# Cross-attention followed by a ternary-weight feed-forward layer, with residuals

A Trainium2 kernel in raw Bass, and a series of changes to it. Each change is traced through the code, then its result is given.

The first block runs attention over `NB` batches and the second runs the feed-forward layer over `NT = NB * T` row blocks; the printed counts correspond to `C` = 2, `HC` = 4 and `T` = 2. In each block all five engines call `steps`, a software pipeline in which step `i` works on several batches at different stages, with one-off work hung in by `aside`. Pipelined buffers mostly have two or four slots picked by the step's parity or its value modulo four, and PSUM is cut by hand into banks that several stages share. Within a block, engines and DMAs are ordered against each other by counting semaphores, whose awaited values are mostly computed from the batch number. The first block stores its result in `out`, and the second loads it back into `res`, adds the feed-forward result and stores it again.

## The inputs

The reference program's inputs, by name, type and shape:

~~~text
x: float32 [64, 256, 256]
ctx_768: float32 [64, 120, 192]
L0_xattn_Wq: float32 [256, 256]
L0_xattn_Wk: float32 [192, 256]
L0_xattn_Wv: float32 [192, 256]
L0_xattn_Wo: float32 [256, 256]
L0_xattn_bo: float32 [256]
L0_ffn_ln1_g: float32 [256]
L0_ffn_ln1_b: float32 [256]
L0_ffn_w1: float32 [1024, 256]
L0_ffn_b1: float32 [1024]
L0_ffn_ln2_g: float32 [1024]
L0_ffn_ln2_b: float32 [1024]
L0_ffn_w2: float32 [256, 1024]
L0_ffn_b2: float32 [256]
~~~

## The kernel

This version passes the check below. Parts that the changes do not touch are left out, as marked.

~~~python
from contextlib import ExitStack
import numpy as np
import concourse.bass as bass
from concourse import mybir
P = 128
ALU = mybir.AluOpType
ACT = mybir.ActivationFunctionType
AX = mybir.AxisListType
F32 = mybir.dt.float32
F16 = mybir.dt.float16
BF16 = mybir.dt.bfloat16
HEADS = 8
LN_EPS = 1e-5
QMAX = 127.0
CLIP = 1e-5
MAGIC = 12582912.0
def live(b, n):
    return not isinstance(b, int) or 0 <= b < n
def after(eng, sem, count):
    if not (isinstance(count, int) and count <= 0):
        eng.wait_ge(sem, count)
def steps(eng, first, last, skew_first, skew_last, body, unroll=2, aside={}):
    skew_last -= (skew_last - skew_first) % unroll
    for i in range(first, skew_first):
        body(i, i % unroll)
        if i in aside:
            aside[i]()
    with eng.Fori(skew_first, skew_last - unroll + 1, unroll) as i:
        for n in range(unroll):
            body(i + n, n)
    for i in range(skew_last, last):
        body(i, i % unroll)
        if i in aside:
            aside[i]()
def xattn_ffn(nc, x, ctx_kv, wq, wk, wv, wo, bo, ln1_g, ln1_b, w1, b1, ln2_g, ln2_b, w2, b2, out):
    NB, ROWS, D = x.shape
    _, KV, DC = ctx_kv.shape
    F = w1.shape[0]
    T = ROWS // P
    C = D // P
    CP = DC // 2
    FC = F // P
    HD = D // HEADS
    HC = HEADS // C
    SCALE = float(HD) ** -0.5
    TERMS = 3 * HD
    STACK = TERMS + 2
    NBIAS = 6
    with ExitStack() as ctx:
        def sb(name, shape, dt=F32, scope=ctx):
            return scope.enter_context(nc.sbuf_tensor(name, shape, dt))
        def sem(name):
            return ctx.enter_context(nc.semaphore(name))
        banks = ctx.enter_context(nc.psum_tensor("banks", [P, 8, 512], F32))
# ... lines 55 to 61 left out
        SR = 32 // (C * T)
# ... lines 63 to 157 left out
        hq_done = sem("hq_done")
        xr_loaded = [sem(f"xr_loaded{p}") for p in range(2)]
        x1_stored = [sem(f"x1_stored{p}") for p in range(2)]
        xr_done = sem("xr_done")
        h_centred = sem("h_centred")
        hq_cast = sem("hq_cast")
        res_loaded = [sem(f"res_loaded{p}") for p in range(2)]
        xt_p = bank[0].rearrange("p (c n) -> p c n", c=C)
        y_p = bank[0].rearrange("p (t n) -> p t n", t=T)
        q_p = bank[1].rearrange("p (c n) -> p c n", c=C)
        ctxt_p = bank[2][0:CP, 0:2 * KV].rearrange("p (c n) -> p c n", c=2)
        v_p = bank[2][0:KV, 512 - D:512]
        k_p = bank[3][:, 0:C * KV].rearrange("p (c n) -> p c n", c=C)
        s_p = pair_a
        nmt_p = pair_a[0:2 * HEADS, 0, 0:ROWS // 2].bitcast(F16)
        sc_p = pair_b
        o_p = pair_b[:, 0, :].rearrange("p (c n) -> p c n", c=C)
# ... lines 175 to 216 left out
        def left(b):
            return min(b, NB) if isinstance(b, int) else b
        N_CONST = 6 + C * T
        with nc.Block() as block:
            @block.sync
            def _(sp):
                for dst, src in (
                    (wk_sb[:, :, :], wk.rearrange("(c p) n -> p c n", p=CP)),
                    (wq_sb[:, :, :], wq.rearrange("(c p) n -> p c n", p=P)),
                    (wv_sb[:, :, :], wv.rearrange("(c p) n -> p c n", p=CP)),
                    (wo_sb[:, :, :], wo.rearrange("(c p) n -> p c n", p=P)),
                    (bo_bc[:, :], bo.rearrange("(a n) -> a n", a=1).to_broadcast([P, D])),
                ):
                    sp.dma_start(dst, src).then_inc(s_load, 16)
                def load_ffn_weights():
                    for dst, src in (
                        (w1_raw[:, :, :], w1.rearrange("(c p) n -> p c n", p=P)),
                        (w2_raw[:, :, :], w2.rearrange("(c p) n -> p c n", p=P)),
                        (b1_row[:, :], b1.rearrange("(a n) -> a n", a=1)),
                    ):
                        sp.dma_start(dst, src).then_inc(w_load, 16)
                    for dst, src in ((g1_bc, ln1_g), (b1n_bc, ln1_b), (b2_bc, b2)):
                        n = src.shape[0]
                        sp.dma_start(dst[:, :], src.rearrange("(a n) -> a n", a=1).to_broadcast([P, n])).then_inc(rows_load, 16)
                def place_bias():
                    sp.wait_ge(s_b1, 4)
                    for n, part in enumerate((0, 1, 2, 0, 1, 0)):
                        sp.dma_start(bias_mov[n:n + 1, :], b1_part[0:1, part, :]).then_inc(bias_load, 16)
                aside = {-4: load_ffn_weights, 3: place_bias}
                def restack(b, p):
                    sp.wait_ge(qlo_done, b + 1)
                    for n, (q, k) in enumerate(((0, 2), (1, 2), (0, 3))):
                        for j in range(HC):
                            sp.dma_start(stack[HD * n:HD * n + HD, p, :, j, :, :],
                                         parts[HD * j:HD * j + HD, p, q:k + 1:k - q, :, :]).then_inc(stacked[p], 16)
                def step(i, n):
                    p = n % 2
                    b = i - 2
                    if live(b, NB):
                        sp.wait_ge(h_centred, b + 1)
                        sp.dma_start(out[b].rearrange("(t p) n -> p t n", p=P), xr[:, p, :, :]).then_inc(x1_stored[p], 16)
                    if live(i + 2, NB):
                        restack(i + 2, p)
                    if live(i, NB):
                        after(sp, x1_stored[p], (i - p) * 8)
                        sp.dma_start(xr[:, p, :, :], x[i].rearrange("(t p) n -> p t n", p=P)).then_inc(xr_loaded[p], 16)
                    b = i + 4
                    if live(b, NB):
                        after(sp, ctxt_ps, b - 1)
                        sp.dma_start(ctx_in[:, p, :], ctx_kv[b]).then_inc(ctx_loaded[p], 16)
                sp.wait_ge(stack_ready, 4)
                steps(sp, A0, A1, L0, L1, step, 4, aside)
                for p in range(2):
                    sp.wait_ge(x1_stored[p], NB * 8)
                sp.wait_ge(bias_load, 16 * NBIAS)
            @block.gpsimd
            def _(pool):
# ... lines 274 to 286 left out
                def spreading():
                    pool.memset(spread[:, :, :], 0.0).then_inc(s_spread, 1)
                    n = 1
                    for c in range(C * T):
                        for j in range(HC):
                            pool.wait_ge(s_spread, n)
                            v = spread[:, c, 32 * j:32 * j + 32]
                            pool.affine_select(out=v, in_=v, compare_op=ALU.not_equal, fill=1.0,
                                               base=-(32 * j + SR * c), pattern=[[0, 32]],
                                               channel_multiplier=1).then_inc(s_spread, 1)
                            n += 1
                    pool.wait_ge(s_load, 16 * 5)
                def mean_weight():
                    pool.wait_ge(s_prep, 6)
                aside = {-5: identities, -3: spreading, 1: mean_weight}
                def load(b, p):
                    after(pool, xn_done, b - 1)
                    pool.dma_start(x_in[:, p, :, :], x[b].rearrange("(t p) n -> p t n", p=P)).then_inc(x_loaded[p], 16)
                def step(i, n):
                    p, q = n % 2, 1 - n % 2
                    b = i - 1
                    if live(b, NB):
                        pool.wait_ge(xr_loaded[q], (b - q) * 8 + 16)
                        for t in range(T):
                            last = pool.tensor_tensor(xr[:, q, t, :], xr[:, q, t, :], bo_bc[:, :], ALU.add)
                        last.then_inc(xr_done, 1)
                    if live(i + 5, NB):
                        load(i + 5, 1 - p)
                    b = i + 4
                    if live(b, NB):
                        pool.wait_ge(stats_done, b + 1)
                        pool.tensor_tensor(x_r[:, p, :], x_ve[:, p, :], neg_half[:, 0:T], ALU.pow).then_inc(pool_chain, 1)
                        after(pool, xt_ps, b - 1)
                        pool.wait_ge(pool_chain, b + 1)
                    c = i - 3
                    if live(c, NB):
                        after(pool, bias_kept, c - 1)
                        pool.wait_ge(h_scales, c + 1)
                        pool.tensor_tensor(h_qs[:, q, :], h_inv[:, q, :], q_max[:, :], ALU.mult)
                        pool.tensor_tensor(h_a[:, q, :], h_inv[:, q, :], inv_dq1[:, 0:1].to_broadcast([P, T]), ALU.mult).then_inc(split_chain, 1)
                    if live(b, NB):
                        for t in range(T):
                            last = pool.tensor_scalar(xn[:, p, t, :], x_in[:, p, t, :], x_nm[:, p, t:t + 1],
                                                      x_r[:, p, t:t + 1], ALU.add, ALU.mult)
                        last.then_inc(xn_done, 1)
                    b = i - 3
                    if live(b, NB):
                        pool.wait_ge(split_chain, b * 5 + 1)
                        pool.tensor_tensor(bias_p[:, q, :, 0:3], h_a[:, q, :].unsqueeze(2).to_broadcast([P, T, 3]),
                                           ones[:, 0:3 * T].rearrange("p (t n) -> p t n", t=T), ALU.mult).then_inc(split_chain, 1)
                        for t in range(T):
                            last = pool.tensor_scalar(h[:, q, t, :], h[:, q, t, :], h_qs[:, q, t:t + 1], MAGIC,
                                                      ALU.mult, ALU.add)
                        last.then_inc(hq_done, 1)
                        pool.wait_ge(split_chain, b * 5 + 2)
                        pool.tensor_tensor(h_res[:, q, :], h_a[:, q, :], bias_p[:, q, :, 0], ALU.subtract).then_inc(split_chain, 1)
                        pool.wait_ge(split_chain, b * 5 + 3)
                        pool.tensor_tensor(bias_p[:, q, :, 3:5], h_res[:, q, :].unsqueeze(2).to_broadcast([P, T, 2]),
                                           ones[:, 0:2 * T].rearrange("p (t n) -> p t n", t=T), ALU.mult).then_inc(split_chain, 1)
                        pool.wait_ge(split_chain, b * 5 + 4)
                        pool.tensor_tensor(h_res2[:, q, :], h_res[:, q, :], bias_p[:, q, :, 3], ALU.subtract).then_inc(split_chain, 1)
                        pool.wait_ge(split_chain, b * 5 + 5)
                        pool.tensor_tensor(bias_p[:, q, :, 5], h_res2[:, q, :], ones[:, 0:T], ALU.mult).then_inc(bias_done, 1)
                    b = i - 1
                    if live(b, NB):
                        pool.wait_ge(x1_norm, b + 1)
                        pool.tensor_tensor(f_r1[:, q, :], f_ve[:, q, :], neg_half[:, 0:T], ALU.pow).then_inc(f_chain, 1)
                        pool.wait_ge(f_chain, b * 6 + 1)
                        pool.tensor_tensor(f_sq[:, q, :], f_r1[:, q, :], f_r1[:, q, :], ALU.mult).then_inc(f_chain, 1)
                        pool.wait_ge(f_chain, b * 6 + 2)
                        pool.tensor_tensor(f_v2[:, q, :], f_sq[:, q, :], f_mv[:, q, :, 1], ALU.mult).then_inc(f_chain, 1)
                        pool.wait_ge(f_chain, b * 6 + 3)
                        pool.tensor_tensor(f_e2[:, q, :], f_v2[:, q, :], eps_t[:, :], ALU.add).then_inc(f_chain, 1)
                        pool.wait_ge(f_chain, b * 6 + 4)
                        pool.tensor_tensor(f_r2[:, q, :], f_e2[:, q, :], neg_half[:, 0:T], ALU.pow).then_inc(f_chain, 1)
                        pool.wait_ge(f_chain, b * 6 + 5)
                        pool.tensor_tensor(f_r[:, q, :], f_r1[:, q, :], f_r2[:, q, :], ALU.mult).then_inc(f_chain, 1)
                steps(pool, A0, A1, L0, L1, step, 4, aside)
            @block.vector
            def _(dve):
# ... lines 367 to 369 left out
                for c in range(C * T):
                    dve.memset(sum_sel[:, c, SR * c:SR * (c + 1)], 1.0).then_inc(s_const, 1)
                def fixed_rows():
                    for p in range(2):
                        dve.memset(stack[:, p, 1, :, :, :], 1.0).then_inc(stack_ready, 1)
                        dve.memset(parts[:, p, 2:4, :, KV:ROWS], 0.0).then_inc(stack_ready, 1)
                def magnitudes():
                    dve.wait_ge(w_load, 16 * 3)
                    for m, w in enumerate((w1_raw, w2_raw)):
                        dve.tensor_reduce(w_abs[:, m:m + 1], w[:, :, :], AX.XY, ALU.add,
                                          apply_absolute_value=True).then_inc(s_prep, 1)
                def ternary(m, w, wt):
                    dve.tensor_scalar(w[:, :, :], w[:, :, :], w_inv[:, m:m + 1], MAGIC, ALU.mult, ALU.add).then_inc(s_prep, 1)
                    dve.wait_ge(s_prep, 7 + 3 * m)
                    dve.tensor_scalar(w[:, :, :], w[:, :, :], MAGIC, 1.0, ALU.subtract, ALU.min).then_inc(s_prep, 1)
                    dve.wait_ge(s_prep, 8 + 3 * m)
                    dve.tensor_scalar(wt[:, :, :], w[:, :, :], -1.0, None, ALU.max).then_inc(s_prep, 1)
                def mean_magnitude():
                    rows()
                    dve.wait_ge(s_wtr, 1)
                    dve.tensor_scalar(w_mean[:, :], pair_b[:, 0, 0:2], 1.0 / (F * D), CLIP, ALU.mult, ALU.max).then_inc(s_prep, 1)
                    dve.wait_ge(s_prep, 3)
                    dve.reciprocal(w_inv[:, :], w_mean[:, :]).then_inc(s_prep, 1)
                    dve.tensor_scalar(dq_w[:, :], w_mean[:, :], 1.0 / QMAX, None, ALU.mult).then_inc(s_prep, 1)
                    dve.wait_ge(s_prep, 5)
                    dve.tensor_scalar(inv_dq1[:, :], w_inv[:, 0:1], QMAX, None, ALU.mult).then_inc(s_prep, 1)
                def first_weight():
                    ternary(0, w1_raw, w1_q)
                def second_weight():
                    ternary(1, w2_raw, w2_q)
                def rows():
                    dve.wait_ge(rows_load, 16 * 3)
                    dve.wait_ge(s_const, N_CONST)
                def split_bias():
                    dve.tensor_copy(b1_part[:, 0, :], b1_row[:, :]).then_inc(s_b1, 1)
                    dve.wait_ge(s_b1, 1)
                    dve.tensor_tensor(b1_res[:, :], b1_row[:, :], b1_part[:, 0, :], ALU.subtract).then_inc(s_b1, 1)
                    dve.wait_ge(s_b1, 2)
                    dve.tensor_copy(b1_part[:, 1, :], b1_res[:, :]).then_inc(s_b1, 1)
                    dve.wait_ge(s_b1, 3)
                    dve.tensor_tensor(b1_part[:, 2, :], b1_res[:, :], b1_part[:, 1, :], ALU.subtract).then_inc(s_b1, 1)
                aside = {-5: fixed_rows, -2: magnitudes, -1: mean_magnitude, 0: first_weight, 1: second_weight, 2: split_bias}
                def step(i, n):
                    p, q = n % 2, 1 - n % 2
                    def negated_max(b, q, t):
                        dve.wait_ge(max_ps, b * T + t + 1)
                        dve.tensor_reduce(neg_max[:, q, t, :].rearrange("p (h g) -> p g h", g=C),
                                          s_p[:, :, 0:HC * KV].rearrange("p g (h k) -> p g h k", h=HC),
                                          AX.X, ALU.max, negate=True).then_inc(max_done, 1)
# ... lines 419 to 443 left out
                    if live(b, NB):
                        dve.wait_ge(aggr_done, b + 1)
                        dve.tensor_scalar(x_nm[:, p, :], x_mv[:, p, :, 0], -1.0, None, ALU.mult)
                        dve.tensor_scalar(x_ve[:, p, :], x_mv[:, p, :, 1], LN_EPS, None, ALU.add).then_inc(stats_done, 1)
                    c = i - 2
                    if live(c, NB):
# ... lines 450 to 466 left out
                    if live(b, NB):
                        negated_max(b, q, 1)
                        after(dve, nmt_ps, b - 1)
                        dve.wait_ge(max_done, b * T + T)
                        dve.tensor_copy(nm_part[:, q, :, 0:HEADS], neg_max[:, q, :, :]).then_inc(nm_done, 1)
                        dve.wait_ge(nm_done, b * 2 + 1)
                        dve.tensor_tensor(nm_part[:, q, :, HEADS:2 * HEADS], neg_max[:, q, :, :],
                                          nm_part[:, q, :, 0:HEADS], ALU.subtract).then_inc(nm_done, 1)
                    if live(i, NB):
                        dve.wait_ge(o_ps, i + 1)
# ... lines 477 to 484 left out
                    if live(i, NB):
# ... lines 486 to 488 left out
                        dve.wait_ge(spread_ps, i + 1)
                        dve.tensor_tensor(o_t[:, p, :, :], spread_p, o_t[:, p, :, :], ALU.mult).then_inc(on_done, 1)
                    if live(b, NB):
                        if not live(i, NB):
# ... lines 493 to 500 left out
                    if live(b, NB):
                        dve.wait_ge(x1_chain, b + 1)
                        dve.tensor_scalar(f_ve[:, q, :], f_mv[:, q, :, 1], LN_EPS, None, ALU.add).then_inc(x1_norm, 1)
                    if live(c, NB):
                        dve.wait_ge(h_chain, c * 3 + 2)
                        dve.tensor_scalar(h_clip[:, p, :], h_max[:, p, :], CLIP, None, ALU.max).then_inc(h_chain, 1)
                    if live(b, NB):
                        after(dve, hq_cast, b - 1)
                        for t in range(T):
                            last = dve.scalar_tensor_tensor(out=h[:, q, t, :], in0=xr[:, q, t, :],
                                                            scalar=f_mv[:, q, t, 0:1], in1=g1_bc[:, :],
                                                            op0=ALU.subtract, op1=ALU.mult)
                        last.then_inc(h_centred, 1)
                    b = i - 3
                    if live(b, NB):
                        dve.wait_ge(bias_done, b + 1)
                        dve.tensor_tensor(bias_row[:, b, :, :], bias_p[:, q, :, :],
                                          ones[:, 0:T * NBIAS].rearrange("p (t n) -> p t n", t=T), ALU.mult).then_inc(bias_kept, 1)
                    if live(c, NB):
                        dve.wait_ge(h_chain, c * 3 + 3)
                        dve.reciprocal(h_inv[:, p, :], h_clip[:, p, :]).then_inc(h_scales, 1)
                        dve.tensor_tensor(h_dq[:, c, :], h_clip[:, p, :], dq_w[:, 0:1].to_broadcast([P, T]), ALU.mult)
                steps(dve, A0, A1, L0, L1, step, 4, aside)
            @block.scalar
            def _(act):
                def place_weights():
                    for n in range(1, C + 3):
                        act.wait_ge(s_wtr, n + 1)
                        t = (w1_t[:, n - 1, :] if n <= C else
                             w2_t[:, 4 * (n - C - 1):4 * (n - C), :].rearrange("p f n -> p (f n)"))
                        act.activation(t, pair_b[:, n % 2, :].bitcast(BF16), ACT.Copy).then_inc(s_wcp, 1)
                aside = {NB: place_weights}
                def exps(b, p, units):
                    for u in units:
                        if u == 0:
                            after(act, o_ps, b - 1)
                        act.wait_ge(sc_ps, b * 4 + u + 1)
                        act.activation(probs[:, p, 2 * u:2 * u + 2, :],
                                       sc_p[0:KV, u % 2, :].rearrange("p (h n) -> p h n", h=2),
                                       ACT.Exp, scale=SCALE).then_inc(probs_done, 1)
                def step(i, n):
                    p, q = n % 2, 1 - n % 2
                    b = i + 2
                    if live(b, NB):
                        after(act, stacked[p], (b - p) * 96)
                        act.wait_ge(k_ps, b + 1)
                        act.activation(parts[:, p, 2, :, 0:KV], k_p, ACT.Copy).then_inc(khi_done, 1)
                        act.wait_ge(q_ps, b + 1)
                        act.activation(parts[:, p, 0, :, :], q_p, ACT.Copy).then_inc(qhi_done, 1)
                    if live(i, NB):
                        exps(i, p, (0, 1, 2, 3))
                    if live(i, NB):
                        after(act, y_ps, i - 1)
                        act.wait_ge(ov_ps, i + 1)
                        act.activation(o_t[:, p, :, :], o_p, ACT.Copy).then_inc(ot_done, 1)
                    b = i + 3
                    if live(b, NB):
                        act.wait_ge(ctxt_ps, b + 1)
                        act.activation(ctx_t[:, q, :, :], ctxt_p, ACT.Copy).then_inc(ctxt_done, 1)
                        act.wait_ge(xt_ps, b + 1)
                        act.activation(xt[:, q, :, :], xt_p, ACT.Copy).then_inc(xt_done, 1)
                    b = i + 2
                    if live(b, NB):
                        act.wait_ge(v_ps, b + 1)
                        act.activation(v_sb[:, p, :], v_p, ACT.Copy).then_inc(v_done, 1)
                    b = i + 1
                    if live(b, NB):
                        after(act, sc_ps, 4 * (b - 1))
                        after(act, nm_stacked[q], (b - q) * 8)
                        act.wait_ge(nmt_ps, b + 1)
                        act.activation(nm_t[:, q, :], nmt_p, ACT.Copy).then_inc(nmt_done, 1)
                        act.wait_ge(nmt_done, b + 1)
                        act.dma_start(stack[TERMS:STACK, q, 0, :, :, :], nm_t[:, q, :]).then_inc(nm_stacked[q], 16)
                    b = i - 3
                    if live(b, NB):
                        act.wait_ge(hq_done, b + 1)
                        act.activation(hq[:, b, :, :], h[:, q, :, :], ACT.Copy, bias=-MAGIC).then_inc(hq_cast, 1)
                steps(act, A0, A1, L0, L1, step, 4, aside)
            @block.tensor
            def _(pe):
                def scores(b, p, units):
                    for u in units:
                        if u == 0:
                            pe.wait_ge(nm_stacked[p], (b - p) * 8 + 16)
                            after(pe, ot_done, b)
                        after(pe, probs_done, b * 4 + u - 1)
                        for n in range(2):
                            h = 2 * u + n
                            last = pe.matmul(sc_p[0:KV, u % 2, n * ROWS:(n + 1) * ROWS],
                                             stack[:, p, 1, h % HC, h // HC, 0:KV], stack[:, p, 0, h % HC, h // HC, :],
                                             start=True, stop=True)
                        last.then_inc(sc_ps, 1)
                def maxima(b, p, t):
                    if t == 0:
                        after(pe, nmt_done, b)
                        pe.wait_ge(stacked[p], (b - p) * 96 + 192)
                    after(pe, max_done, b * T + t)
                    for h in range(HEADS):
                        last = pe.matmul(s_p[:, h // HC, (h % HC) * KV:(h % HC + 1) * KV],
                                         stack[0:TERMS, p, 0, h % HC, h // HC, t * P:(t + 1) * P],
                                         stack[0:TERMS, p, 1, h % HC, h // HC, 0:KV], start=True, stop=True)
                    last.then_inc(max_ps, 1)
                pe.wait_ge(s_id, 6)
                pe.wait_ge(s_load, 16 * 5)
                def sum_magnitudes():
                    pe.wait_ge(s_prep, 2)
                    pe.wait_ge(s_const, N_CONST)
                    pe.matmul(pair_b[:, 0, 0:2], ones[:, :], w_abs[:, :], start=True, stop=True).then_inc(s_wtr, 1)
                def turn_first():
                    pe.wait_ge(s_prep, 9)
                    for c in range(C):
                        for f in range(FC):
                            mm = pe.transpose(pair_b[:, (c + 1) % 2, 64 * f:64 * f + 64].bitcast(BF16),
                                              w1_q[:, f, c * P:(c + 1) * P], ident_b[:, :])
                        mm.then_inc(s_wtr, 1)
                def turn_second():
                    pe.wait_ge(s_prep, 12)
                    for g in range(2):
                        n = C + 1 + g
                        pe.wait_ge(s_wcp, n - 2)
                        for f in range(4):
                            for c in range(C):
                                o = 64 * (2 * f + c)
                                mm = pe.transpose(pair_b[:, n % 2, o:o + 64].bitcast(BF16),
                                                  w2_q[:, c, (4 * g + f) * P:(4 * g + f + 1) * P], ident_b[:, :])
                        mm.then_inc(s_wtr, 1)
                def last_constants():
                    pe.wait_ge(stack_ready, 4)
                    pe.wait_ge(s_spread, 1 + C * T * HC)
                def before_scores():
                    sum_magnitudes()
                    last_constants()
                    pe.wait_ge(s_prep, 3)
                def turn_weights():
                    turn_first()
                    turn_second()
                aside = {-1: before_scores, NB: turn_weights}
                def step(i, n):
                    p, q = n % 2, 1 - n % 2
                    def project(t):
                        if t == 0:
                            after(pe, xt_done, left(i + 3))
                            pe.wait_ge(on_done, i)
                        for c in range(C):
                            last = pe.matmul(y_p[:, t, :], o_t[:, q, c, t * P:(t + 1) * P],
                                             wo_sb[:, c, :], start=(c == 0), stop=(c == C - 1))
                        if t == T - 1:
                            last.then_inc(y_ps, 1)
                    def query(b, m):
                        if m == 0:
                            after(pe, qlo_done, b)
                            pe.wait_ge(xt_done, b + 1)
                        for c in range(C):
                            last = pe.matmul(q_p[:, m, :], wq_sb[:, c, m * P:(m + 1) * P],
                                             xt[:, q, c, :], start=(c == 0), stop=(c == C - 1))
                        if m == C - 1:
                            last.then_inc(q_ps, 1)
# ... lines 658 to 663 left out
                    if live(i, NB):
                        scores(i, p, (2, 3))
                    if live(i + 1, NB):
                        maxima(i + 1, q, 0)
                    if live(i, NB):
                        pe.wait_ge(v_done, i + 1)
                        for c in range(C):
                            pe.wait_ge(probs_done, i * 4 + 3 + c)
                            for j in range(HC):
                                h = HC * c + j
                                last = pe.matmul(o_p[32 * j:32 * j + 32, c, :], v_sb[:, p, h * HD:(h + 1) * HD],
                                                 probs[:, p, h, :], start=True, stop=True, skip_group_check=True)
                        last.then_inc(ov_ps, 1)
                        for c in range(C):
# ... lines 678 to 736 left out
        NT = NB * T
# ... lines 738 to 750 left out
        g_max = sb("g_max", [P, 2])
        g_clip = sb("g_clip", [P, 2])
        g_inv = sb("g_inv", [P, 2])
        g_qs = sb("g_qs", [P, 2])
        g_dq = sb("g_dq", [P, 4])
        g_t = sb("g_t", [P, 2, FC, P], BF16)
        res = sb("res", [P, 2, D])
        gains_loaded = sem("gains_loaded")
        ht_ps = sem("ht_ps")
        ht_done = sem("ht_done")
        u_ps = sem("u_ps")
        gelu_done = sem("gelu_done")
        gnm_done = sem("gnm_done")
# ... lines 764 to 768 left out
        g_scales = sem("g_scales")
        gdq_done = sem("gdq_done")
        gqs_done = sem("gqs_done")
        gq_done = sem("gq_done")
        res_done = sem("res_done")
        gt_ps = sem("gt_ps")
        gt_done = sem("gt_done")
        y2_ps = sem("y2_ps")
        out_done = sem("out_done")
        stored = [sem(f"stored{p}") for p in range(2)]
        gt_p = banks[:, 0:2, :].rearrange("p g (f n) -> p (g f) n", n=P)
        y2_p = bank[2][:, 0:D]
        ht_p = bank[3][:, 0:C * P // 2].bitcast(BF16).rearrange("p (c n) -> p c n", c=C)
        biast_p = bank[3][0:NBIAS, 512 - P:512]
        u_p = [pair_a.rearrange("p a n -> p (a n)"), pair_b.rearrange("p a n -> p (a n)")]
        out_rows = out.rearrange("b (t p) n -> (b t) p n", p=P)
        A0, A1, L0, L1 = -4, NT + 3, 8, NT - 4
        with nc.Block() as block:
            @block.sync
            def _(sp):
                for dst, src in ((g2_bc, ln2_g), (b2n_bc, ln2_b)):
                    sp.dma_start(dst[:, :], src.rearrange("(a n) -> a n", a=1).to_broadcast([P, F])).then_inc(gains_loaded, 16)
                def step(j, n):
                    q = 1 - n % 2
                    if live(j - 3, NT):
                        sp.wait_ge(out_done, j - 2)
                        sp.dma_start(out_rows[j - 3], res[:, q, :]).then_inc(stored[q], 16)
                    b = j - 1
                    if live(b, NT):
                        after(sp, stored[q], (b - q) * 8)
                        sp.dma_start(res[:, q, :], out_rows[b]).then_inc(res_loaded[q], 16)
                steps(sp, A0, A1, L0, L1, step, 8)
                for p in range(2):
                    sp.wait_ge(stored[p], NT * 8)
            @block.gpsimd
            def _(pool):
                def step(j, n):
                    p, q = n % 2, 1 - n % 2
                    r = n % 4
                    b = j + 2
                    if live(b, NT):
                        after(pool, g_centred, b - 1)
                        pool.wait_ge(gelu_done, b + 1)
                        pool.tensor_tensor(g_nm[:, p:p + 1], g_sum[:, p:p + 1], neg_inv_f[:, 0:1], ALU.mult).then_inc(gnm_done, 1)
                    if live(b, NT):
                        after(pool, g_chain, j * 3 + 1)
                        pool.wait_ge(ssq_done, b + 1)
                        pool.tensor_tensor(g_var[:, p:p + 1], g_ssq[:, p:p + 1], inv_f3[:, 0:1], ALU.mult).then_inc(gr_chain, 1)
                        pool.wait_ge(gr_chain, b * 2 + 1)
                        pool.tensor_tensor(g_ve[:, p:p + 1], g_var[:, p:p + 1], eps_t[:, 0:1], ALU.add).then_inc(gr_chain, 1)
                        pool.wait_ge(gr_chain, b * 2 + 2)
                        pool.tensor_tensor(g_r[:, p:p + 1], g_ve[:, p:p + 1], neg_half[:, 0:1], ALU.pow).then_inc(gr_done, 1)
                    b = j - 2
                    if live(b, NT):
                        pool.wait_ge(res_loaded[p], (b - p) * 8 + 16)
                        pool.tensor_tensor(res[:, p, :], res[:, p, :], b2_bc[:, :], ALU.add).then_inc(res_done, 1)
                    if live(j, NT):
                        pool.wait_ge(g_scales, j + 1)
                        pool.tensor_tensor(g_qs[:, p:p + 1], g_inv[:, p:p + 1], q_max[:, 0:1], ALU.mult).then_inc(gqs_done, 1)
                        pool.wait_ge(gqs_done, j + 1)
                        pool.tensor_tensor(g_dq[:, r:r + 1], g_clip[:, p:p + 1], dq_w[:, 1:2], ALU.mult).then_inc(gdq_done, 1)
                        pool.tensor_scalar(gn[:, r, :], gn[:, r, :], g_qs[:, p:p + 1], MAGIC,
                                           ALU.mult, ALU.add).then_inc(gq_done, 1)
                steps(pool, A0, A1, L0, L1, step, 8)
            @block.vector
            def _(dve):
                dve.wait_ge(gains_loaded, 32)
                def step(j, n):
                    p, q = n % 2, 1 - n % 2
                    r, r1 = n % 4, (n + 1) % 4
                    if live(j, NT):
                        dve.wait_ge(g_centred, j + 1)
                        dve.wait_ge(gr_done, j + 1)
                        dve.scalar_tensor_tensor(out=gn[:, r, :], in0=gn[:, r, :], scalar=g_r[:, p:p + 1],
                                                 in1=b2n_bc[:, :], op0=ALU.mult, op1=ALU.add).then_inc(g_chain, 1)
                    if live(j - 3, NT):
                        dve.wait_ge(res_done, j - 2)
                        dve.wait_ge(gdq_done, j - 2)
                        dve.wait_ge(y2_ps, j - 2)
                        dve.scalar_tensor_tensor(out=res[:, q, :], in0=y2_p, scalar=g_dq[:, r1:r1 + 1],
                                                 in1=res[:, q, :], op0=ALU.mult, op1=ALU.add).then_inc(out_done, 1)
                    if live(j, NT):
                        dve.wait_ge(g_chain, j * 3 + 1)
                        dve.tensor_reduce(g_max[:, p:p + 1], gn[:, r, :], AX.X, ALU.max,
                                          apply_absolute_value=True).then_inc(g_chain, 1)
                    if live(j + 1, NT):
                        after(dve, gt_ps, j - 2)
                        dve.wait_ge(gnm_done, j + 2)
                        dve.scalar_tensor_tensor(out=gn[:, r1, :], in0=g[:, q, :], scalar=g_nm[:, q:q + 1],
                                                 in1=g2_bc[:, :], op0=ALU.add, op1=ALU.mult).then_inc(g_centred, 1)
                    if live(j, NT):
                        dve.wait_ge(g_chain, j * 3 + 2)
                        dve.tensor_scalar(g_clip[:, p:p + 1], g_max[:, p:p + 1], CLIP, None, ALU.max).then_inc(g_chain, 1)
                        dve.wait_ge(g_chain, j * 3 + 3)
                        dve.reciprocal(g_inv[:, p:p + 1], g_clip[:, p:p + 1]).then_inc(g_scales, 1)
                steps(dve, A0, A1, L0, L1, step, 8)
            @block.scalar
            def _(act):
                def step(j, n):
                    p, q = n % 2, 1 - n % 2
                    b = j + 2
                    if live(b, NT):
                        after(act, g_centred, b - 1)
                        act.wait_ge(u_ps, b + 1)
                        act.activation(g[:, p, :], u_p[p], ACT.Gelu, scale=h_dq_rows[:, b, :],
                                       accum_out=g_sum[:, p:p + 1]).then_inc(gelu_done, 1)
                    b = j - 2
                    if live(b, NT):
                        act.wait_ge(gt_ps, b + 1)
                        after(act, y2_ps, b - 1)
                        act.activation(g_t[:, p, :, :], gt_p, ACT.Copy, bias=-MAGIC).then_inc(gt_done, 1)
                    b = j + 2
                    if live(b, NT):
                        act.wait_ge(gelu_done, b + 1)
                        after(act, gr_chain, (b - 2) * 2 + 1)
                        act.activation(g_dev[:, p, :], g[:, p, :], ACT.Square, scale=-float(F),
                                       bias=g_sum[:, p:p + 1], accum_out=g_ssq[:, p:p + 1]).then_inc(ssq_done, 1)
                    b = j + 4
                    if live(b, NT):
                        act.wait_ge(ht_ps, b + 1)
                        after(act, u_ps, b - 1)
                        act.activation(h_t[:, p, :, :], ht_p, ACT.Copy)
                        act.activation(bias_st[:, p, :], biast_p, ACT.Copy).then_inc(ht_done, 1)
                steps(act, A0, A1, L0, L1, step, 8)
            @block.tensor
            def _(pe):
                def step(j, n):
                    p, q = n % 2, 1 - n % 2
                    r2 = (n - 2) % 4
                    b = j - 2
                    if live(b, NT):
                        pe.wait_ge(gq_done, b + 1)
                        after(pe, gt_done, b)
                        for f in range(FC):
                            last = pe.transpose(gt_p[:, f, :], gn[:, r2, f * P:(f + 1) * P], ident[:, :])
                        last.then_inc(gt_ps, 1)
                    b = j + 4
                    if live(b, NT):
                        after(pe, ht_done, b)
                        for c in range(C):
                            pe.transpose(ht_p[:, c, :], hq_rows[:, b, c * P:(c + 1) * P], ident_b[:, :])
                        pe.matmul(biast_p, bias_rows[:, b, :], ident_b[:, :], start=True, stop=True).then_inc(ht_ps, 1)
                    b = j + 3
                    if live(b, NT):
                        pe.wait_ge(ht_done, b + 1)
                        after(pe, gelu_done, b - 1)
                        for n in range(F // 512):
                            cols = slice(n * 512, (n + 1) * 512)
                            for c in range(C):
                                pe.matmul(u_p[q][:, cols], h_t[:, q, c, :], w1_t[:, c, cols],
                                          start=(c == 0), stop=False)
                            last = pe.matmul(u_p[q][:, cols], bias_st[:, q, :], bias_mov[:, cols],
                                             start=False, stop=True)
                        last.then_inc(u_ps, 1)
                    b = j - 2
                    if live(b, NT):
                        pe.wait_ge(gt_done, b + 1)
                        after(pe, out_done, b)
                        for f in range(FC):
                            last = pe.matmul(y2_p, g_t[:, p, f, :], w2_t[:, f, :],
                                             start=(f == 0), stop=(f == FC - 1))
                        last.then_inc(y2_ps, 1)
                steps(pe, A0, A1, L0, L1, step, 8)
INS = ["x", "ctx_768", "L0_xattn_Wq", "L0_xattn_Wk", "L0_xattn_Wv", "L0_xattn_Wo", "L0_xattn_bo",
       "L0_ffn_ln1_g", "L0_ffn_ln1_b", "L0_ffn_w1", "L0_ffn_b1", "L0_ffn_ln2_g", "L0_ffn_ln2_b",
       "L0_ffn_w2", "L0_ffn_b2"]
def kernel(**inputs):
# ... lines 936 to 939 left out
    for name in INS:
        a = np.ascontiguousarray(inputs[name])
        arrays[f"in_{name}"] = a
        args.append(nc.dram_tensor(f"in_{name}", a.shape, mybir.dt.from_np(a.dtype), kind="ExternalInput").ap())
    out = nc.dram_tensor("out", inputs["x"].shape, F32, kind="ExternalOutput").ap()
# ... lines 945 to 948 left out
~~~

## The check

Each version is built for the chip and then run in the instruction-level simulator with its race detector on. The run must end, and the outputs must be finite and agree with the reference within bounds. A version can fail by a data race (a PSUM bank conflict among them), a semaphore race, a deadlock, NaN or inf, wrong values, a read of memory that it has not written, or a refusal by the build. The simulator fills memory that was never written with NaN and refuses most reads of bytes that still belong to an earlier tile.

## Change 1, to the kernel above

~~~diff
--- before.py
+++ after.py
@@ -667,8 +667,8 @@
                         maxima(i + 1, q, 0)
                     if live(i, NB):
                         pe.wait_ge(v_done, i + 1)
+                        pe.wait_ge(probs_done, i * 4 + 4)
                         for c in range(C):
-                            pe.wait_ge(probs_done, i * 4 + 3 + c)
                             for j in range(HC):
                                 h = HC * c + j
                                 last = pe.matmul(o_p[32 * j:32 * j + 32, c, :], v_sb[:, p, h * HD:(h + 1) * HD],
~~~

The change moves the `pe` wait on `probs_done` out of the loop over `c`, so both halves of the `o_p` matmuls start after one wait for `i * 4 + 4`. Two things are to be checked: whether `probs_done` can reach that count without anything `pe` issues after the wait, and whether every read of `sc_p` in the bank under `o_p` is over when the matmuls write it.

`exps` posts `probs_done` once per unit, four times per batch, so `i * 4 + 4` stands for unit 3 of batch `i`. The scores of units 2 and 3 come from `scores(i, p, (2, 3))`, above the wait in the same step. The version it starts from passes, and its second pass over `c` already waits for `i * 4 + 4`. Between its two waits stand only the four matmuls of `c = 0`. They carry no `then_inc`; `ov_ps` is posted after the loop. No engine can have waited for them, so the count is reached without them.

`o_p` is `pair_b[:, 0, :]`, and `exps` reads `sc_p[0:KV, u % 2, :]`, so units 0 and 2 read that bank. Each activation posts `probs_done` on completion, and the Trainium skill's PSUM page states that the ScalarE queue is strict FIFO. At `i * 4 + 4` all four units have finished: the reads of both halves of `pair_b` are over, and all eight heads of `probs` are written before the first matmul.

Verdict: it passes the check.

Result: the version passed the check.

## Change 2, on top of change 1

~~~diff
--- before.py
+++ after.py
@@ -255,11 +255,11 @@
                     if live(b, NB):
                         sp.wait_ge(h_centred, b + 1)
                         sp.dma_start(out[b].rearrange("(t p) n -> p t n", p=P), xr[:, p, :, :]).then_inc(x1_stored[p], 16)
-                    if live(i + 2, NB):
-                        restack(i + 2, p)
                     if live(i, NB):
                         after(sp, x1_stored[p], (i - p) * 8)
                         sp.dma_start(xr[:, p, :, :], x[i].rearrange("(t p) n -> p t n", p=P)).then_inc(xr_loaded[p], 16)
+                    if live(i + 2, NB):
+                        restack(i + 2, p)
                     b = i + 4
                     if live(b, NB):
                         after(sp, ctxt_ps, b - 1)
@@ -408,7 +408,7 @@
                     dve.tensor_copy(b1_part[:, 1, :], b1_res[:, :]).then_inc(s_b1, 1)
                     dve.wait_ge(s_b1, 3)
                     dve.tensor_tensor(b1_part[:, 2, :], b1_res[:, :], b1_part[:, 1, :], ALU.subtract).then_inc(s_b1, 1)
-                aside = {-5: fixed_rows, -2: magnitudes, -1: mean_magnitude, 0: first_weight, 1: second_weight, 2: split_bias}
+                aside = {-5: fixed_rows, -4: magnitudes, -3: first_weight, -2: second_weight, -1: split_bias}
                 def step(i, n):
                     p, q = n % 2, 1 - n % 2
                     def negated_max(b, q, t):
@@ -523,13 +523,13 @@
                 steps(dve, A0, A1, L0, L1, step, 4, aside)
             @block.scalar
             def _(act):
-                def place_weights():
-                    for n in range(1, C + 3):
+                def place_weights(turned):
+                    for n in turned:
                         act.wait_ge(s_wtr, n + 1)
                         t = (w1_t[:, n - 1, :] if n <= C else
                              w2_t[:, 4 * (n - C - 1):4 * (n - C), :].rearrange("p f n -> p (f n)"))
                         act.activation(t, pair_b[:, n % 2, :].bitcast(BF16), ACT.Copy).then_inc(s_wcp, 1)
-                aside = {NB: place_weights}
+                aside = {-2: lambda: place_weights((1, 2)), -1: lambda: place_weights((3, 4))}
                 def exps(b, p, units):
                     for u in units:
                         if u == 0:
@@ -566,11 +566,14 @@
                     b = i + 1
                     if live(b, NB):
                         after(act, sc_ps, 4 * (b - 1))
-                        after(act, nm_stacked[q], (b - q) * 8)
+                        after(act, nm_stacked[q], (b - q) * 16)
                         act.wait_ge(nmt_ps, b + 1)
                         act.activation(nm_t[:, q, :], nmt_p, ACT.Copy).then_inc(nmt_done, 1)
                         act.wait_ge(nmt_done, b + 1)
-                        act.dma_start(stack[TERMS:STACK, q, 0, :, :, :], nm_t[:, q, :]).then_inc(nm_stacked[q], 16)
+                        for n in range(2):
+                            r = TERMS + n
+                            act.dma_start(stack[r:r + 1, q, 0, :, :, :],
+                                          nm_t[n * HEADS:(n + 1) * HEADS, q, :]).then_inc(nm_stacked[q], 16)
                     b = i - 3
                     if live(b, NB):
                         act.wait_ge(hq_done, b + 1)
@@ -581,7 +584,7 @@
                 def scores(b, p, units):
                     for u in units:
                         if u == 0:
-                            pe.wait_ge(nm_stacked[p], (b - p) * 8 + 16)
+                            pe.wait_ge(nm_stacked[p], (b - p) * 16 + 32)
                             after(pe, ot_done, b)
                         after(pe, probs_done, b * 4 + u - 1)
                         for n in range(2):
~~~

The change issues `restack` after the `xr` load, gives the vector and scalar engines new `aside` tables for weight preparation, and splits the `nm_t` transfer in two. Two things are to be checked: whether `s_prep` reaches every count that `ternary`, `pool` and `pe` wait for, with `w_inv` written before use, and whether `s_wtr` can reach the counts `place_weights` waits for at its new steps.

In the version it starts from, `s_prep` gets 2 counts from `magnitudes`, 4 from `mean_magnitude` (`w_mean`, `w_inv`, `dq_w`, `inv_dq1`) and 3 from each `ternary`; hence the wait for `7 + 3 * m`. The line that fills `w_inv` is `dve.reciprocal(w_inv[:, :], w_mean[:, :])` in `mean_magnitude`. The new vector table lists `fixed_rows`, `magnitudes`, `first_weight`, `second_weight` and `split_bias`, so `mean_magnitude` is never called. At step -3 `first_weight` opens with a `tensor_scalar` that takes `w_inv[:, m:m + 1]` as its scalar, with no wait before it. It multiplies `w1_raw` by memory that nothing has written. Behind it, `s_prep` stands at 3 while 7 is awaited.

`place_weights((1, 2))` waits for `s_wtr` at 2 after step -2, whereas `pe` posts 1 in `sum_magnitudes` and the next count only in `turn_weights` at `NB`. By then `pe` needs `xt_done` from the stopped `act`, which is a second fault. A stall shows only once everything is quiet; the read of `w_inv` happens before that.

Verdict: it reads memory that it has not written, or goes out of bounds.

Result: the version read memory that it had not written, or went out of bounds.

~~~text
RuntimeError: Attempt to read data for sbuf tensor w_inv (id: 39) accessed memory that's uninitialized
~~~

## Change 3, on top of change 1

~~~diff
--- before.py
+++ after.py
@@ -566,11 +566,14 @@
                     b = i + 1
                     if live(b, NB):
                         after(act, sc_ps, 4 * (b - 1))
-                        after(act, nm_stacked[q], (b - q) * 8)
+                        after(act, nm_stacked[q], (b - q) * 16)
                         act.wait_ge(nmt_ps, b + 1)
                         act.activation(nm_t[:, q, :], nmt_p, ACT.Copy).then_inc(nmt_done, 1)
                         act.wait_ge(nmt_done, b + 1)
-                        act.dma_start(stack[TERMS:STACK, q, 0, :, :, :], nm_t[:, q, :]).then_inc(nm_stacked[q], 16)
+                        for n in range(2):
+                            r = TERMS + n
+                            act.dma_start(stack[r:r + 1, q, 0, :, :, :],
+                                          nm_t[n * HEADS:(n + 1) * HEADS, q, :]).then_inc(nm_stacked[q], 16)
                     b = i - 3
                     if live(b, NB):
                         act.wait_ge(hq_done, b + 1)
@@ -581,7 +584,7 @@
                 def scores(b, p, units):
                     for u in units:
                         if u == 0:
-                            pe.wait_ge(nm_stacked[p], (b - p) * 8 + 16)
+                            pe.wait_ge(nm_stacked[p], (b - p) * 16 + 32)
                             after(pe, ot_done, b)
                         after(pe, probs_done, b * 4 + u - 1)
                         for n in range(2):
~~~

The change replaces the single DMA from `nm_t` into `stack` rows `TERMS` to `STACK` by one DMA per row, and doubles the `nm_stacked` counts in `act` and `scores`. Two things are to be checked: whether each `nm_stacked` count equals the increments of all transfers it stands for, and whether each row of `stack` receives the same `nm_t` rows in the same head order as before.

Each batch now issues two DMAs on `nm_stacked[q]`, 32 counts in all, and a semaphore serves every second batch. Before batch `b` its slot has had `(b - q) / 2` batches, which is `(b - q) * 16` counts: exactly what `act` awaits before it rewrites `nm_t`. `scores` awaits `(b - p) * 16 + 32`, those counts plus both transfers of batch `b`. Each wait asks for the full sum, so no half-finished pair of transfers satisfies it.

`stack[TERMS:STACK, q, 0, :, :, :]` has two rows of `HC * C` = 8 runs of `ROWS` values, and `nm_t[:, q, :]` has 16 rows of `ROWS`. The single DMA walked both sides in order, so row `TERMS` took source rows 0 to 7 and row `TERMS + 1` took 8 to 15. The loop sends `nm_t[n * HEADS:(n + 1) * HEADS, q, :]` to row `TERMS + n`, which gives 0 to 7 and 8 to 15 again. Within a row the eight source rows still fill the `(HC, C)` positions in order, the order of `neg_max`.

Verdict: it passes the check.

Result: the version passed the check.

## Change 4, on top of change 3

~~~diff
--- before.py
+++ after.py
@@ -670,8 +670,8 @@
                         maxima(i + 1, q, 0)
                     if live(i, NB):
                         pe.wait_ge(v_done, i + 1)
-                        pe.wait_ge(probs_done, i * 4 + 4)
                         for c in range(C):
+                            pe.wait_ge(probs_done, i * 4 + 3 + c)
                             for j in range(HC):
                                 h = HC * c + j
                                 last = pe.matmul(o_p[32 * j:32 * j + 32, c, :], v_sb[:, p, h * HD:(h + 1) * HD],
~~~

The change puts the `pe` wait on `probs_done` back inside the loop over `c`, with the count `i * 4 + 3 + c` for each half of the heads. Two things are to be checked: whether the heads of `probs` read in half `c` are all written at that count, and whether `exps` has finished reading the `sc_p` bank that `o_p` overwrites when the first half starts.

`exps` handles unit `u` by writing `probs[:, p, 2 * u:2 * u + 2, :]` and posting `probs_done` once, so count `i * 4 + u + 1` belongs to unit `u`. With `HC` = 4, half `c = 0` reads heads 0 to 3, which units 0 and 1 write; its count `i * 4 + 3` covers units 0, 1 and 2. Half `c = 1` reads heads 4 to 7 from units 2 and 3, and its count `i * 4 + 4` covers unit 3. The posts come in unit order, because the Trainium skill's PSUM page gives ScalarE a strict FIFO queue. Both halves read finished heads.

`o_p` is `pair_b[:, 0, :]`, while the scores of unit `u` lie in `sc_p[0:KV, u % 2, ...]`. Units 0 and 2 use the half under `o_p`; units 1 and 3 use `pair_b[:, 1, :]`. Count `i * 4 + 3` is posted when unit 2's activation completes, so both reads of the shared bank are over. Unit 3 may still be reading while `c = 0` runs, but it reads the other bank.

Verdict: it passes the check.

Result: the version passed the check.

## Change 5, to the kernel above

~~~diff
--- before.py
+++ after.py
@@ -754,6 +754,7 @@
         g_qs = sb("g_qs", [P, 2])
         g_dq = sb("g_dq", [P, 4])
         g_t = sb("g_t", [P, 2, FC, P], BF16)
+        y2 = sb("y2", [P, 2, D])
         res = sb("res", [P, 2, D])
         gains_loaded = sem("gains_loaded")
         ht_ps = sem("ht_ps")
@@ -774,6 +775,7 @@
         gt_ps = sem("gt_ps")
         gt_done = sem("gt_done")
         y2_ps = sem("y2_ps")
+        y2_done = sem("y2_done")
         out_done = sem("out_done")
         stored = [sem(f"stored{p}") for p in range(2)]
         gt_p = banks[:, 0:2, :].rearrange("p g (f n) -> p (g f) n", n=P)
@@ -818,6 +820,11 @@
                         pool.tensor_tensor(g_ve[:, p:p + 1], g_var[:, p:p + 1], eps_t[:, 0:1], ALU.add).then_inc(gr_chain, 1)
                         pool.wait_ge(gr_chain, b * 2 + 2)
                         pool.tensor_tensor(g_r[:, p:p + 1], g_ve[:, p:p + 1], neg_half[:, 0:1], ALU.pow).then_inc(gr_done, 1)
+                    b = j - 3
+                    if live(b, NT):
+                        pool.wait_ge(y2_done, b + 1)
+                        pool.wait_ge(res_done, b + 1)
+                        pool.tensor_tensor(res[:, q, :], res[:, q, :], y2[:, q, :], ALU.add).then_inc(out_done, 1)
                     b = j - 2
                     if live(b, NT):
                         pool.wait_ge(res_loaded[p], (b - p) * 8 + 16)
@@ -841,12 +848,6 @@
                         dve.wait_ge(gr_done, j + 1)
                         dve.scalar_tensor_tensor(out=gn[:, r, :], in0=gn[:, r, :], scalar=g_r[:, p:p + 1],
                                                  in1=b2n_bc[:, :], op0=ALU.mult, op1=ALU.add).then_inc(g_chain, 1)
-                    if live(j - 3, NT):
-                        dve.wait_ge(res_done, j - 2)
-                        dve.wait_ge(gdq_done, j - 2)
-                        dve.wait_ge(y2_ps, j - 2)
-                        dve.scalar_tensor_tensor(out=res[:, q, :], in0=y2_p, scalar=g_dq[:, r1:r1 + 1],
-                                                 in1=res[:, q, :], op0=ALU.mult, op1=ALU.add).then_inc(out_done, 1)
                     if live(j, NT):
                         dve.wait_ge(g_chain, j * 3 + 1)
                         dve.tensor_reduce(g_max[:, p:p + 1], gn[:, r, :], AX.X, ALU.max,
@@ -857,6 +858,7 @@
                         dve.scalar_tensor_tensor(out=gn[:, r1, :], in0=g[:, q, :], scalar=g_nm[:, q:q + 1],
                                                  in1=g2_bc[:, :], op0=ALU.add, op1=ALU.mult).then_inc(g_centred, 1)
                     if live(j, NT):
+                        after(dve, gdq_done, j - 1)
                         dve.wait_ge(g_chain, j * 3 + 2)
                         dve.tensor_scalar(g_clip[:, p:p + 1], g_max[:, p:p + 1], CLIP, None, ALU.max).then_inc(g_chain, 1)
                         dve.wait_ge(g_chain, j * 3 + 3)
@@ -866,12 +868,19 @@
             def _(act):
                 def step(j, n):
                     p, q = n % 2, 1 - n % 2
+                    r1 = (n + 1) % 4
                     b = j + 2
                     if live(b, NT):
                         after(act, g_centred, b - 1)
                         act.wait_ge(u_ps, b + 1)
                         act.activation(g[:, p, :], u_p[p], ACT.Gelu, scale=h_dq_rows[:, b, :],
                                        accum_out=g_sum[:, p:p + 1]).then_inc(gelu_done, 1)
+                    b = j - 3
+                    if live(b, NT):
+                        act.wait_ge(y2_ps, b + 1)
+                        act.wait_ge(gdq_done, b + 1)
+                        after(act, out_done, b - 1)
+                        act.activation(y2[:, q, :], y2_p, ACT.Copy, scale=g_dq[:, r1:r1 + 1]).then_inc(y2_done, 1)
                     b = j - 2
                     if live(b, NT):
                         act.wait_ge(gt_ps, b + 1)
@@ -923,7 +932,7 @@
                     b = j - 2
                     if live(b, NT):
                         pe.wait_ge(gt_done, b + 1)
-                        after(pe, out_done, b)
+                        after(pe, y2_done, b)
                         for f in range(FC):
                             last = pe.matmul(y2_p, g_t[:, p, f, :], w2_t[:, f, :],
                                              start=(f == 0), stop=(f == FC - 1))
~~~

The change has `act` scale `y2_p` into a new buffer `y2` and `pool` add it to `res`, in place of one vector instruction, with new waits on `y2_done`, `gdq_done` and `out_done`. Two things are to be checked: whether `g_clip`, `g_dq`, `y2_p` and `y2` keep their values until their last reader finishes, and whether the waits among `act`, `pool`, `pe` and `sp` close no cycle.

`g_clip` has two slots; before batch `j` rewrites one, `after(dve, gdq_done, j - 1)` covers `pool`'s read for batch `j - 2`. `g_dq` has four; `pool` writes batch `j` at the end of step `j`, after awaiting `y2_done` at `j - 2`, so `act` has read batch `j - 4`. `pe` awaits `y2_done` at `b` before batch `b` enters `y2_p`, so `act` has read every earlier one. `act` awaits `out_done` at `b - 1` before writing `y2`, so `pool` has added batch `b - 2`, the slot's last user.

At step `j`, `act`'s new waits need `y2_ps` from `pe` step `j - 1`, `gdq_done` from `pool` step `j - 3` and `out_done` from `pool` step `j - 2`. `pool` needs `y2_done` from `act` step `j` and its own `res_done` from step `j - 1`. `pe` needs `y2_done` from `act` step `j`, whose new work asks nothing later of `pe`. `sp` stores batch `j - 3` after `pool`'s addition in step `j`, and its load for `pool` step `j` belongs to step `j - 1`. `dve` needs `gdq_done` from `pool` step `j - 2`. Every chain runs back to earlier work.

Verdict: it passes the check.

Result: the version passed the check.

## Change 6, on top of change 5

~~~diff
--- before.py
+++ after.py
@@ -161,7 +161,6 @@
         xr_done = sem("xr_done")
         h_centred = sem("h_centred")
         hq_cast = sem("hq_cast")
-        res_loaded = [sem(f"res_loaded{p}") for p in range(2)]
         xt_p = bank[0].rearrange("p (c n) -> p c n", c=C)
         y_p = bank[0].rearrange("p (t n) -> p t n", t=T)
         q_p = bank[1].rearrange("p (c n) -> p c n", c=C)
@@ -755,7 +754,8 @@
         g_dq = sb("g_dq", [P, 4])
         g_t = sb("g_t", [P, 2, FC, P], BF16)
         y2 = sb("y2", [P, 2, D])
-        res = sb("res", [P, 2, D])
+        RB = 4
+        res = sb("res", [P, RB, D])
         gains_loaded = sem("gains_loaded")
         ht_ps = sem("ht_ps")
         ht_done = sem("ht_done")
@@ -777,7 +777,8 @@
         y2_ps = sem("y2_ps")
         y2_done = sem("y2_done")
         out_done = sem("out_done")
-        stored = [sem(f"stored{p}") for p in range(2)]
+        res_loaded = [sem(f"res_loaded{p}") for p in range(RB)]
+        stored = [sem(f"stored{p}") for p in range(RB)]
         gt_p = banks[:, 0:2, :].rearrange("p g (f n) -> p (g f) n", n=P)
         y2_p = bank[2][:, 0:D]
         ht_p = bank[3][:, 0:C * P // 2].bitcast(BF16).rearrange("p (c n) -> p c n", c=C)
@@ -791,22 +792,22 @@
                 for dst, src in ((g2_bc, ln2_g), (b2n_bc, ln2_b)):
                     sp.dma_start(dst[:, :], src.rearrange("(a n) -> a n", a=1).to_broadcast([P, F])).then_inc(gains_loaded, 16)
                 def step(j, n):
-                    q = 1 - n % 2
-                    if live(j - 3, NT):
-                        sp.wait_ge(out_done, j - 2)
-                        sp.dma_start(out_rows[j - 3], res[:, q, :]).then_inc(stored[q], 16)
-                    b = j - 1
-                    if live(b, NT):
-                        after(sp, stored[q], (b - q) * 8)
-                        sp.dma_start(res[:, q, :], out_rows[b]).then_inc(res_loaded[q], 16)
+                    b, r = j - 3, (n + 1) % RB
+                    if live(b, NT):
+                        sp.wait_ge(out_done, b + 1)
+                        sp.dma_start(out_rows[b], res[:, r, :]).then_inc(stored[r], 16)
+                    b, r = j, n % RB
+                    if live(b, NT):
+                        after(sp, stored[r], (b - r) * (16 // RB))
+                        sp.dma_start(res[:, r, :], out_rows[b]).then_inc(res_loaded[r], 16)
                 steps(sp, A0, A1, L0, L1, step, 8)
-                for p in range(2):
-                    sp.wait_ge(stored[p], NT * 8)
+                for r in range(RB):
+                    sp.wait_ge(stored[r], NT * 16 // RB)
             @block.gpsimd
             def _(pool):
                 def step(j, n):
                     p, q = n % 2, 1 - n % 2
-                    r = n % 4
+                    r, r1, r2 = n % 4, (n + 1) % 4, (n + 2) % 4
                     b = j + 2
                     if live(b, NT):
                         after(pool, g_centred, b - 1)
@@ -824,11 +825,11 @@
                     if live(b, NT):
                         pool.wait_ge(y2_done, b + 1)
                         pool.wait_ge(res_done, b + 1)
-                        pool.tensor_tensor(res[:, q, :], res[:, q, :], y2[:, q, :], ALU.add).then_inc(out_done, 1)
+                        pool.tensor_tensor(res[:, r1, :], res[:, r1, :], y2[:, q, :], ALU.add).then_inc(out_done, 1)
                     b = j - 2
                     if live(b, NT):
-                        pool.wait_ge(res_loaded[p], (b - p) * 8 + 16)
-                        pool.tensor_tensor(res[:, p, :], res[:, p, :], b2_bc[:, :], ALU.add).then_inc(res_done, 1)
+                        pool.wait_ge(res_loaded[r2], (b - r2) * (16 // RB) + 16)
+                        pool.tensor_tensor(res[:, r2, :], res[:, r2, :], b2_bc[:, :], ALU.add).then_inc(res_done, 1)
                     if live(j, NT):
                         pool.wait_ge(g_scales, j + 1)
                         pool.tensor_tensor(g_qs[:, p:p + 1], g_inv[:, p:p + 1], q_max[:, 0:1], ALU.mult).then_inc(gqs_done, 1)
~~~

The change gives `res` four slots with one `res_loaded` and one `stored` semaphore each, and has `sp` load a row block one step earlier. Two things are to be checked: whether `sp` and `pool` name the same slot of `res` for every batch at each step, and whether each count on `res_loaded` and `stored` matches the transfers its slot has had, the final waits included.

`steps` runs with unroll 8 from `L0` = 8, so `n` equals `j` modulo 8 and also fixes `j` modulo 4. `sp` loads batch `j` into slot `n % RB`, which is `j` modulo 4. `pool` adds `b2_bc` for batch `j - 2` in `r2 = (n + 2) % 4` and adds `y2` for batch `j - 3` in `r1 = (n + 1) % 4`; both equal the batch modulo 4. `sp` stores batch `j - 3` from `(n + 1) % RB`, the same slot.

Batch `b` is preceded in its slot by `(b - r) / 4` batches, each adding 16 to either semaphore. That is `(b - r) * (16 // RB)`, the count awaited on `stored[r]` before a load; its newest store, batch `b - 4`, was issued one `sp` step earlier. `pool` awaits the same sum plus 16 on `res_loaded[r2]`, its own load included. The final waits ask `NT * 16 // RB` per slot, or `NT / 4` stores. The first block's `x1_stored` waits of `NB * 8` on both parities need an even `NB`, so `NT = NB * T` with `T` = 2 divides by 4.

Verdict: it passes the check.

Result: the version passed the check.

## Change 7, to the kernel above

~~~diff
--- before.py
+++ after.py
@@ -581,7 +581,7 @@
                 def scores(b, p, units):
                     for u in units:
                         if u == 0:
-                            pe.wait_ge(nm_stacked[p], (b - p) * 8 + 16)
+                            pe.wait_ge(nm_stacked[p], (b - p) * 16 + 32)
                             after(pe, ot_done, b)
                         after(pe, probs_done, b * 4 + u - 1)
                         for n in range(2):
~~~

The change raises the count that `scores` waits for on `nm_stacked[p]` from `(b - p) * 8 + 16` to `(b - p) * 16 + 32`. Two things are to be checked: whether the DMAs that `act` issues up to batch `b` bring `nm_stacked[p]` to that count, and whether `act` can issue any further DMA on that semaphore without `sc_ps` from the waiting `scores`.

`act` issues one DMA per batch from `nm_t`, with `.then_inc(nm_stacked[q], 16)`, and the two semaphores take alternate batches. After the transfer of batch 0, issued in `act` step -1 where `b = i + 1` is 0, `nm_stacked[0]` stands at 16. For `b = 0` and `p = 0`, `scores` now awaits `(b - p) * 16 + 32`, which is 32. A second transfer on this semaphore belongs to batch 2, and `act` issues it in step 1.

Before step 1, `act` has to finish step 0, where `exps(0, p, (0, 1, 2, 3))` begins with `act.wait_ge(sc_ps, b * 4 + u + 1)`, a wait for 1. `sc_ps` is posted at the end of each unit in `scores`, and unit 0 of batch 0 stands behind the wait for 32. So `pe` holds at 16 of 32, `act` holds at `sc_ps` 0 of 1, and the DMA of batch 2 stays behind `act`. Even past that point `after(act, sc_ps, 4 * (b - 1))` would ask for 4. Neither engine can move.

Verdict: it deadlocks.

Result: the version deadlocked.

~~~text
DeadlockException: Deadlock detected!
simulate(): machine quiescent with 31 timeline(s) still parked — deadlock:
  core 0 I-1394: parked on SemWait { wait: SyncWait { sync_type: semaphore, id: 142, ant_name: Some("sc_ps"), wait_mode: sem_ge_imm, wait_value: Some(4), wait_reg: None }, receive_overhead_ns: 11 }
  core 0 I-2466: parked on SemWait { wait: SyncWait { sync_type: semaphore, id: 142, ant_name: Some("sc_ps"), wait_mode: sem_ge_imm, wait_value: Some(1), wait_reg: None }, receive_overhead_ns: 8 }
  core 0 I-2468: parked on DeviceAcquire { device: Engine { engine: Activation, component: WAIT_STAGE }, role: OTHER, parts: DeviceParts { mask: 65535, mode: 0 } }
  core 0 I-2470: parked on DeviceAcquire { device: Engine { engine: Activation, component: WAIT_STAGE }, role: OTHER, parts: DeviceParts { mask: 65535, mode: 0 } }
[cut]
~~~
